# A change to a kernel

A Trainium2 kernel in raw Bass. Each change is traced through the code before it is run; then its result is given, and at the end why.

## The inputs

The reference program's inputs, by name, type and shape:

~~~text
x: float32 [8, 128, 128]
cond_8: float32 [8, 8]
L0_cond_W_base: float32 [128, 128]
L0_cond_b_base: float32 [128]
L0_cond_As: float32 [8, 16, 128]
L0_cond_Bs: float32 [8, 128, 16]
L0_ffn_router_w: float32 [8, 128]
L0_ffn_w1: float32 [8, 512, 128]
L0_ffn_b1: float32 [8, 512]
L0_ffn_w2: float32 [8, 128, 512]
L0_ffn_b2: float32 [8, 128]
L1_cond_W_up: float32 [8, 256, 128]
L1_cond_b_up: float32 [8, 256]
L1_cond_W_gate: float32 [8, 256, 128]
L1_cond_b_gate: float32 [8, 256]
L1_cond_W_down: float32 [8, 128, 256]
L1_cond_b_down: float32 [8, 128]
L1_ffn_Wg: float32 [128, 8]
L1_ffn_W1: float32 [8, 128, 512]
L1_ffn_b1: float32 [8, 512]
L1_ffn_W2: float32 [8, 512, 128]
L1_ffn_b2: float32 [8, 128]
~~~

## The kernel

This version passes the check below. Parts that the changes do not touch are left out, as marked.

~~~python
from contextlib import ExitStack
import numpy as np
import concourse.bass as bass
from concourse import mybir
P = 128
T, C = 1024, 128
NC = T // P
E = 8
R = 16
F = 512
NF = F // P
FW = F + NF
H = 256
# ... lines 14 to 27 stand in the diff
DIGITS = [float(NJ) ** -(s + 1) for s in range(6)] + [2.0 ** -25]
STEPS = len(DIGITS)
NEG = -3.0e38
F32 = mybir.dt.float32
BF16 = mybir.dt.bfloat16
I32 = mybir.dt.int32
I16 = mybir.dt.int16
U32 = mybir.dt.uint32
# ... lines 36 to 43 stand in the diff
    _n += _w
CONSTS = _n
BO, RT, CR, WB, LA, BB = 0, P, P + E, P + 2 * E, 2 * P + 2 * E, 3 * P + 2 * E
FIRST = BB + 1
B2R, C2R, CNR = 0, E * C, 2 * E * C
ROWS = CNR + NC * E
WU, WG, WD, BU, BG, BD = 0, H, 2 * H, 3 * H, 3 * H + 2, 3 * H + 4
CW = 3 * H + 5
def constants():
    t = np.zeros((P, CONSTS), np.float32)
    p = np.arange(P)
    def put(name, v):
        a, b = _AT[name]
        t[:, a:b] = v
    put("ident", np.eye(P))
    put("tri", p[:, None] < p[None, :])
# ... lines 60 to 70 stand in the diff
    return t
def adaln_moe(nc, xT, x, first, second, rows, w1, w2, cond_w, gate_w, v1, c1, v2, consts, out):
    with ExitStack() as ctx:
        def sb(name, shape, dt=F32):
            return ctx.enter_context(nc.sbuf_tensor(name, shape, dt))
        def sem(name):
            return ctx.enter_context(nc.semaphore(name))
        rows0 = nc.dram_tensor("rows0", (T, C), F32).ap()
        rows1 = nc.dram_tensor("rows1", (T, ROW), F32).ap()
        picked = nc.dram_tensor("picked", (K * T, C), F32).ap()
        plane = [nc.dram_tensor(f"plane{e}", (T, C), F32).ap() for e in range(PLANES)]
        bank = [ctx.enter_context(nc.psum_tensor(f"bank{i}", [P, 512], F32)) for i in range(8)]
        xT_sb = sb("xT_sb", [P, T])
# ... lines 84 to 90 left out
        bb_sb = first_sb[:, BB:BB + 1]
        b_sb = sb("b_sb", [P, C])
        w1_sb = sb("w1_sb", [P, E * FW])
        w2_sb = sb("w2_sb", [P, E * NF * C])
        b2_sb = sb("b2_sb", [P, E * C])
        cw_sb = sb("cw_sb", [P, NC, CW])
        gw_sb = sb("gw_sb", [P, P])
        v1_sb = sb("v1_sb", [P, E, F])
        c1_sb = sb("c1_sb", [P, E * NF])
# ... lines 100 to 114 stand in the diff
        m1s = sb("m1s", [P, NC, E])
        gmat = sb("gmat", [P, 2, NC, E])
        bsc = sb("bsc", [P, T])
        w_eff = sb("w_eff", [P, T])
        c_tok = sb("c_tok", [P, NC, C])
        lg = sb("lg", [P, NC, E])
        lg2 = sb("lg2", [P, NC, E])
        eq = sb("eq", [P, NC, E])
        top = sb("top", [P, K, NC])
# ... lines 124 to 152 stand in the diff
        dif2 = sb("dif2", [P, NC])
        scrap = sb("scrap", [P, 1])
        wt = sb("wt", [P, K, NC])
# ... lines 156 to 165 stand in the diff
        cols1 = xT_sb[:].bitcast(BF16).rearrange("p (s i) -> p s i", i=K * NC)
        zero = y0[:, 0:NC].rearrange("p c d -> p (c d)")
        iota_t = y0[:, NC:2 * NC].rearrange("p c d -> p (c d)")
        spread1h = [w2_sb[:, 2 * T:3 * T], w2_sb[:, 3 * T:4 * T],
                    y0[:, 2 * NC:3 * NC].rearrange("p c d -> p (c d)"), hT[:].rearrange("p r f -> p (r f)")]
        idx1f = sb("idx1f", [P, (E - PLANES) * NH])
        part = [(w1_sb, w2_sb)[e // 4][:, T * (e % 4):T * (e % 4) + T] for e in range(PLANES)]
# ... lines 173 to 175 left out
        cexp = sb("cexp", [1, NC], I32)
# ... lines 177 to 184 left out
        reached = bsc[:].bitcast(BF16)[:, 0:T]
# ... lines 186 to 195 left out
        half = sb("half", [P, NC * E], I16)
        loc1 = sb("loc1", [P, E, NC], I16)
        one1 = slot1h[:].rearrange("p s i -> p (s i)").rearrange("p (r s c) -> p r s c", r=2, c=NC)
        hlf1h = sb("hlf1h", [P, NC * E, NH], BF16)
# ... lines 200 to 212 stand in the diff
        cr2_ready, m1_ready, m1s_ready, g_ready, gmat_ready, logits = (sem(n) for n in (
            "cr2_ready", "m1_ready", "m1s_ready", "g_ready", "gmat_ready", "logits"))
        bsc_ready, w_summed, w_eff_ready, cols_ready = (sem(n) for n in (
            "bsc_ready", "w_summed", "w_eff_ready", "cols_ready"))
        hlf1h_ready, hlfv_ready = sem("hlf1h_ready"), [sem("hlfv_ready_0"), sem("hlfv_ready_1")]
# ... lines 218 to 225 stand in the diff
                             "y_ready", "y_kept", "scattered", "xa_ready"))
        PIECES = [(0, 1), (1, 4), (4, NC)]
        got_in = [sem(f"got_in_{h}") for h in range(len(PIECES))]
        x1_ready, x1_turned, x1T_ready, upgate, silu_ready, hid_ready, down, dT_ready = (sem(n) for n in (
            "x1_ready", "x1_turned", "x1T_ready", "upgate", "silu_ready", "hid_ready", "down", "dT_ready"))
        d_turned, row_ready, logits1, tanh_ready, scT_ready, s_turned, sc_ready, rows1_written = (sem(n) for n in (
            "d_turned", "row_ready", "logits1", "tanh_ready", "scT_ready", "s_turned", "sc_ready", "rows1_written"))
        enough_ready, counted, tau_ready, tau_spread, gteq_ready, prefix1, onehot1, slots1, idx1_ready = (sem(n) for n in (
            "enough_ready", "counted", "tau_ready", "tau_spread", "gteq_ready", "prefix1", "onehot1", "slots1", "idx1_ready"))
        gathered1 = [sem(f"gathered1_{e}") for e in range(E)]
        added = [sem(f"added_{e}") for e in range(E)]
        xg_turned, xgT_ready, h1_ready, h1T_ready, y1_ready, y1_kept, y1_sent = (sem(n) for n in (
            "xg_turned", "xgT_ready", "h1_ready", "h1T_ready", "y1_ready", "y1_kept", "y1_sent"))
        zero_ready, zeroed, out_ready, out_done = sem("zero_ready"), sem("zeroed"), sem("out_ready"), sem("out_done")
        part_in = [sem(f"part_in_{e}") for e in range(PLANES)]
# ... lines 241 to 258 stand in the diff
            def load(dst, src, s):
                sp.dma_start(dst, src).then_inc(s, 16)
            load(first_sb[:], first, in_first)
# ... lines 262 to 268 stand in the diff
            for g in range(2):
                sp.wait_ge(c_tok_ready, g + 1)
# ... lines 271 to 283 stand in the diff
                sp.wait_ge(x_turned, 2 * e + 2)
# ... lines 285 to 293 stand in the diff
            sp.wait_ge(x1_ready, NC)
            sp.wait_ge(zero_ready, 1)
            for e in range(PLANES):
                load(plane[e].rearrange("(p r) d -> p (r d)", p=P), zero, zeroed)
            sp.wait_ge(row_ready, NC)
            sp.wait_ge(sc_ready, 2)
            load(rows1.rearrange("(c p) d -> p c d", p=P), row[:], rows1_written)
            for e in range(PLANES):
                sp.wait_ge(added[e], 16 * NH)
                load(part[e].rearrange("p (c d) -> p c d", d=C), plane[e].rearrange("(c p) d -> p c d", p=P), part_in[e])
            for g in range(2):
                sp.wait_ge(out_ready, g + 1)
                load(out.rearrange("(c p) d -> p c d", p=P)[:, 4 * g:4 * g + 4], x1[:, 4 * g:4 * g + 4], out_done)
# ... lines 307 to 319 stand in the diff
                return bass.IndirectOffsetOnAxis(ap=idx[:, i:i + 1].bitcast(U32), axis=0)
            def gather(b):
                if b >= RING:
                    pool.wait_ge(x_turned, b - RING + 1)
# ... lines 324 to 361 stand in the diff
                      allow_small_or_imprecise_dtypes=True).then_inc(iota_ready, 1)
            def gather1(e):
                pool.wait_ge(idx1_ready, e + 1)
                for h in range(NH):
                    i = e * NH + h
                    pool.indirect_dma_start(out=xg[:, i], out_offset=None, in_=rows1,
                                            in_offset=rows_at(idx1, i)).then_inc(gathered1[e], 16)
            def add(e):
                for h in range(NH):
                    pool.wait_ge(y1_kept, NH * e + h + 1)
                    i = e * NH + h
                    pool.indirect_dma_start(out=plane[e], out_offset=rows_at(idx1, i), in_=y1[:, e % 2, h],
                                            in_offset=None).then_inc(added[e], 16)
            pool.wait_ge(hlf1h_ready, 1)
            pool.tensor_tensor(hlfv[:, :, :, 1], hlf1h[:].rearrange("p (c e) h -> p c e h", e=E),
                               const("cval").unsqueeze(2).unsqueeze(3).to_broadcast([P, NC, E, NH]), ALU.mult).then_inc(hlfv_ready[1], 1)
# ... lines 378 to 381 left out
            for e in range(PLANES):
                add(e)
# ... lines 384 to 386 left out
        def _(pe):
            ident = const("ident")
            def keep_warm(out_bank, n):
                for _ in range(n):
                    pe.matmul(out_bank[:], ones[:], ones[:].unsqueeze(1).to_broadcast([P, 4, P]), start=True, stop=True)
            pe.wait_ge(consts_ready, 1)
            keep_warm(bank[7], 6)
            pe.wait_ge(in_first, 16)
            pe.matmul(bank[0][:, 0:E], bT_sb, rt_sb, start=True, stop=True).then_inc(m1_ready, 1)
            keep_warm(bank[7], 1)
            rt_all = rt_sb.unsqueeze(1).to_broadcast([P, NC, E])
# ... lines 398 to 400 left out
            pe.matmul(bank[1][:, NC * E:2 * NC * E], bb_sb.to_broadcast([P, P]), rt_all, start=True, stop=True).then_inc(g_ready, 1)
            keep_warm(bank[7], 3)
            pe.wait_ge(in_xT, 16)
            pe.wait_ge(gmat_ready, 1)
            for c in range(NC):
                mm = pe.matmul(bank[4][:, E * c:E * c + E], xT_sb[:, P * c:P * c + P], gmat[:, 0, c], start=True, stop=True)
            mm.then_inc(logits, 1)
            pe.wait_ge(in_const, 16)
            for g in range(2):
                pe.matmul(bank[2 + g][:], wb_sb, ident.unsqueeze(1).to_broadcast([P, 4, P]), start=True, stop=False)
# ... lines 411 to 413 left out
            def project(g):
                pe.wait_ge(w_eff_ready, g + 1)
                for c in range(4 * g, 4 * g + 4):
# ... lines 417 to 478 stand in the diff
                pe.wait_ge(x1_ready, b + 1)
                if b >= 1:
                    pe.wait_ge(x1T_ready, b)
                pe.transpose(bank[0][:, 0:P], x1[:, b], ident).then_inc(x1_turned, 1)
            def up_gate(b):
# ... lines 484 to 486 left out
                for m in range(4):
                    mm = pe.matmul(bank[2 + b % 2][:, P * m:P * m + P], cw_sb[:, b, P * m:P * m + P], x1T[:, b % 2],
                                   start=True, stop=True)
                mm.then_inc(upgate, 1)
            def down1(b):
# ... lines 492 to 494 left out
                for h in range(2):
                    mm = pe.matmul(bank[4 + b % 2][:, 0:P], cw_sb[:, b, WD + P * h:WD + P * h + P],
                                   hid[:, b % 2, h], start=(h == 0), stop=(h == 1))
                mm.then_inc(down, 1)
            def turn_d(b):
# ... lines 500 to 502 left out
                pe.transpose(bank[6][:, 0:P], dT[:, P * b:P * b + P], ident).then_inc(d_turned, 1)
                mm = pe.matmul(bank[(7, 1)[b // 4]][:, P * (b % 4):P * (b % 4) + P], gw_sb[:], dT[:, P * b:P * b + P],
                               start=True, stop=True)
                if b % 4 == 3:
                    mm.then_inc(logits1, 1)
            pe.wait_ge(in_gw, 32)
# ... lines 509 to 517 left out
            for c in range(NC):
                if c % 4 == 0:
                    pe.wait_ge(scT_ready, c // 4 + 1)
                mm = pe.transpose(bank[2 + c // 4][:, P * (c % 4):P * (c % 4) + P], scT[:, P * c:P * c + P], ident)
                if c % 4 == 3:
                    mm.then_inc(s_turned, 1)
            for s in range(STEPS):
                pe.wait_ge(enough_ready, s + 1)
                pe.matmul(bank[4][:, 0:1], same[:], enough[:], start=True, stop=True).then_inc(counted, 1)
            pe.wait_ge(tau_ready, 1)
            pe.transpose(bank[5][:, 0:P], tau[:].to_broadcast([P, P]), ident).then_inc(tau_spread, 1)
# ... lines 529 to 535 left out
            pe.matmul(bank[3][:, 0:NC * E], tri[:], gteq[:, 1], start=False, stop=True).then_inc(prefix1, 1)
            def find_slots(e):
# ... lines 538 to 540 left out
                for c in range(NC):
                    mm = pe.matmul(bank[1][:, 0:2 * NH], one1[:, e % 2, :, c],
                                   hlfv[:, c, e].rearrange("p v h -> p (v h)"), start=(c == 0), stop=(c == NC - 1))
                mm.then_inc(slots1, 1)
            def turn_xg(e):
# ... lines 546 to 548 left out
                for h in range(NH):
                    mm = pe.transpose(bank[0][:, P * h:P * h + P], xg[:, e * NH + h, 0:C], ident)
                mm.then_inc(xg_turned, 1)
            def up1(e, h):
# ... lines 553 to 556 left out
                for f in range(2):
                    fc = 2 * h + f
                    mm = pe.matmul(bank[2 + u % 3][:, CAP * f:CAP * f + CAP], v1_sb[:, e, P * fc:P * fc + P],
                                   xgT[:, e % 2], start=True, stop=True)
                mm.then_inc(h1_ready, 1)
            def down_e(e):
                pe.wait_ge(h1T_ready, 4 * (e + 1))
                for h in range(NH):
                    if e >= 1:
                        pe.wait_ge(y1_ready, NH * (e - 1) + h + 1)
                    for f in range(NF):
                        mm = pe.matmul(bank[6 + h][:, 0:C], h1T[:, e % 2, f, P * h:P * h + P],
                                       v2_sb[:, e, f], start=(f == 0), stop=(f == NF - 1))
                    mm.then_inc(y1_sent, 1)
            def spread_out(e):
                for h in range(NH):
# ... lines 573 to 575 left out
                    for c in range(NC):
                        mm = pe.matmul(bank[(1, 5)[c // 4]][:, P * (c % 4):P * (c % 4) + P], spread1h[n][:, P * c:P * c + P],
                                       y1[:, e % 2, h], start=(n == 0 and c % 4 == 0), stop=(n == (E - PLANES) * NH - 1 and c % 4 == 3))
                        if n == (E - PLANES) * NH - 1 and c % 4 == 3:
                            mm.then_inc(summed, 1)
            pe.wait_ge(in_v, 16 * 2 * E)
# ... lines 582 to 610 left out
        def _(act):
            act.wait_ge(in_second, 16)
            act.wait_ge(cr2_ready, 1)
            for c in range(NC):
                act.activation(bsc[:, C * c:C * c + C], b_sb[:], ACT.Identity, scale=cr2[:, c:c + 1]).then_inc(bsc_ready, 1)
            act.wait_ge(in_const, 16)
            act.activation(cols0, const("iota").unsqueeze(2).to_broadcast([P, P, K * NC]), ACT.Copy).then_inc(cols_ready, 1)
# ... lines 618 to 623 left out
            act.wait_ge(blk1h_ready, 1)
            act.activation(blkv[:, :, 0], blk1h[:], ACT.Identity, scale=const("pcol")).then_inc(blkv_ready[0], 1)
            act.wait_ge(shift_ready, 1)
            act.activation(expd[:], shifted[:], ACT.Exp).then_inc(exp_ready, 1)
# ... lines 628 to 649 stand in the diff
                    act.wait_ge(upgate, b - 1)
                act.activation(x1T[:, b % 2], bank[0][:, 0:P], ACT.Copy).then_inc(x1T_ready, 1)
            def silu(b):
# ... lines 653 to 655 left out
                for h in range(2):
                    ins = act.activation(su[:, b % 2, h], bank[2 + b % 2][:, P * h:P * h + P], ACT.Silu,
                                         bias=cw_sb[:, b, BU + h:BU + h + 1])
                ins.then_inc(silu_ready, 1)
            def take_d(b):
                act.wait_ge(down, b + 1)
                act.activation(dT[:, P * b:P * b + P], bank[4 + b % 2][:, 0:P], ACT.Identity,
                               bias=cw_sb[:, b, BD:BD + 1]).then_inc(dT_ready, 1)
# ... lines 664 to 688 left out
            act.activation(hlfv[:, :, :, 0].rearrange("p c e h -> p (c e) h"), hlf1h[:], ACT.Identity,
                           scale=const("pcol")).then_inc(hlfv_ready[0], 1)
# ... lines 691 to 695 left out
            def gelu(e, h):
# ... lines 697 to 699 left out
                for f in range(2):
                    fc = 2 * h + f
                    act.activation(h1T[:, e % 2, fc], bank[2 + (2 * e + h) % 3][:, CAP * f:CAP * f + CAP],
                                   ACT.Gelu, bias=c1_sb[:, e * NF + fc:e * NF + fc + 1]).then_inc(h1T_ready, 1)
# ... lines 704 to 716 left out
        def _(v):
            done = [0]
            def link(ins):
                done[0] = done[0] + 1
                ins.then_inc(dve, 1)
                v.wait_ge(dve, done[0])
            def bc(ap, dim, n):
                return ap.unsqueeze(dim).to_broadcast([*ap.shape[:dim], n, *ap.shape[dim:]])
            def int_sum(out_ap, in_ap):
                with nc.allow_low_precision(reason="integers, exact in float32"):
                    return v.tensor_reduce(out_ap, in_ap, AX.X, ALU.add)
            v.memset(ones[:], 1.0).then_inc(consts_ready, 1)
            v.wait_ge(in_first, 16)
            v.tensor_scalar(cr2[:], cr_sb, LORA_SCALE, None, ALU.mult).then_inc(cr2_ready, 1)
            v.wait_ge(cr2_ready, 1)
            v.wait_ge(m1_ready, 1)
            v.tensor_tensor(m1s[:], bc(bank[0][:, 0:E], 1, NC), bc(cr2[:], 2, E), ALU.mult).then_inc(m1s_ready, 1)
            v.wait_ge(g_ready, 1)
            v.tensor_copy(gmat[:].rearrange("p v b e -> p (v b e)"), bank[1][:, 0:2 * NC * E]).then_inc(gmat_ready, 1)
            v.wait_ge(in_const, 16)
            v.tensor_copy(tri[:], const("tri"))
# ... lines 738 to 743 stand in the diff
                                 gmat[:, 1].rearrange("p c e -> p (c e)"), ALU.add))
            for k in range(K):
                src = (lg, lg2)[k]
                link(v.tensor_reduce(top[:, k], src[:], AX.X, ALU.max))
                link(v.tensor_tensor(eq[:], src[:], bc(top[:, k], 2, E), ALU.is_equal))
                link(v.tensor_tensor(eq[:], eq[:], bc(const("rev"), 1, NC), ALU.mult))
                link(v.tensor_reduce(mr[:], eq[:], AX.X, ALU.max))
                link(v.tensor_tensor(sel[:, k], eq[:], bc(mr[:], 2, E), ALU.is_equal))
# ... lines 752 to 806 stand in the diff
            link(v.tensor_scalar(den2[:], den2[:], 1.0, None, ALU.add))
            link(v.reciprocal(wt[:, 0], den2[:]))
            link(v.tensor_tensor(wt[:, 1], wt[:, 0], den[:], ALU.mult))
            v.wait_ge(in_x, 16)
            def add_first(c):
# ... lines 812 to 814 left out
                v.scalar_tensor_tensor(xa[:, c], got[:, 0, c], wt[:, 0, c:c + 1], x_sb[:, c], ALU.mult, ALU.add).then_inc(xa_ready, 1)
            def add_second(c):
                v.wait_ge(xa_ready, c + 1)
                v.scalar_tensor_tensor(x1[:, c], got[:, 1, c], wt[:, 1, c:c + 1], xa[:, c], ALU.mult, ALU.add).then_inc(x1_ready, 1)
            def gate_up(b):
# ... lines 820 to 822 left out
                for h in range(2):
                    ins = v.scalar_tensor_tensor(hid[:, b % 2, h], bank[2 + b % 2][:, P * (2 + h):P * (3 + h)],
                                                 cw_sb[:, b, BG + h:BG + h + 1], su[:, b % 2, h], ALU.add, ALU.mult)
                ins.then_inc(hid_ready, 1)
# ... lines 827 to 839 left out
            for g in range(2):
                v.wait_ge(tanh_ready, g + 1)
                v.tensor_scalar(scT[:, 512 * g:512 * g + 512], th[:, 512 * g:512 * g + 512], 1.0, 0.5, ALU.add,
                                ALU.mult).then_inc(scT_ready, 1)
            v.wait_ge(scT_ready, 2)
            steps = const("steps")
            for s in range(STEPS):
                now = thr[:] if s else steps[:, 0:1]
                link(v.tensor_scalar(reached, scT, now, None, ALU.is_ge, ALU.add, accum_out=count[:]))
                v.tensor_scalar(enough[:], count[:], float(CAP), None, ALU.is_ge).then_inc(enough_ready, 1)
# ... lines 850 to 855 left out
                ins = v.scalar_tensor_tensor(tau[:], bank[4][:, 0:1], DIGITS[s], tau[:], ALU.mult, ALU.add)
# ... lines 857 to 860 left out
            ins.then_inc(tau_ready, 1)
# ... lines 862 to 867 left out
            ins = v.tensor_tensor(at, sc[:], bc(tau_all, 1, NC), ALU.is_equal)
            ins.then_inc(gteq_ready, 1)
# ... lines 870 to 880 left out
            v.tensor_tensor(hlf1h[:], bc(iota[:, 0:NH], 1, NC * E), bc(half[:], 2, NH), ALU.is_equal).then_inc(hlf1h_ready, 1)
            def place(e):
                if e >= 2:
                    v.wait_ge(slots1, e - 1)
                v.tensor_tensor(one1[:, e % 2], cols1[:, :, 0:NC], bc(loc1[:, e], 1, P),
                                ALU.is_equal).then_inc(onehot1, 1)
# ... lines 887 to 890 left out
            def spread_rows():
# ... lines 892 to 894 left out
                for n in range((E - PLANES) * NH):
                    v.tensor_scalar(spread1h[n], iota_t, idx1f[:, n:n + 1], None, ALU.is_equal).then_inc(spread_ready, 1)
            def score(e, h):
# ... lines 898 to 900 left out
                v.tensor_tensor(yb[:, e % 2, h], bank[6 + h][:, 0:C], c2b_sb[:, e], ALU.add).then_inc(y1_ready, 1)
                v.wait_ge(y1_ready, NH * e + h + 1)
                v.tensor_scalar(y1[:, e % 2, h], yb[:, e % 2, h], xg[:, e * NH + h, C + e:C + e + 1], None,
                                ALU.mult).then_inc(y1_kept, 1)
            acc = x1[:].rearrange("p c d -> p (c d)")
# ... lines 906 to 911 stand in the diff
            place(E - 1)
            for e in range(E):
                for h in range(NH):
# ... lines 915 to 923 left out
            for g in range(2):
                v.wait_ge(summed, g + 1)
                v.tensor_tensor(acc[:, 512 * g:512 * g + 512], acc[:, 512 * g:512 * g + 512], bank[(1, 5)[g]][:],
                                ALU.add).then_inc(out_ready, 1)
def kernel(x, cond_8, L0_cond_W_base, L0_cond_b_base, L0_cond_As, L0_cond_Bs, L0_ffn_router_w, L0_ffn_w1,
# ... lines 929 to 932 left out
    a = np.asarray
    table = constants()
    xf = a(x).reshape(T, C)
    parts = (P, E, F // P, C)
# ... lines 937 to 940 left out
        a(L1_cond_b_down).reshape(E, P, 1)], axis=2)
# ... lines 942 to 972 left out
~~~

## The check

Each version is built for the chip and then run in the instruction-level simulator with its race detector on. The run must end, and the outputs must be finite and agree with the reference within bounds. A version can fail by a data race, a semaphore race, a deadlock, NaN or inf, wrong values, a read of memory that it has not written, or a refusal by the build. The simulator fills memory that was never written with NaN and refuses most reads of bytes that still belong to an earlier tile.

## Change 1, to the kernel above

~~~diff
--- before.py
+++ after.py
@@ -14,14 +14,10 @@
 K = 2
 LORA_SCALE = 32.0 / R
 RING = 4
-NB = K * T // P + E - 1
-MIN_BLOCKS = K * T // P
-MIN_GROUPS = MIN_BLOCKS // RING
-MAX_GROUPS = -(-NB // RING)
-NBP = MAX_GROUPS * RING
+NB = K * T // P
+NPAIR = NB + E - 1
 CAP = 256
 NH = CAP // P
-PAD = 4096
 ROW = C + E
 PLANES = 6
 NJ = P // E
@@ -36,8 +32,8 @@
 ALU = mybir.AluOpType
 ACT = mybir.ActivationFunctionType
 AX = mybir.AxisListType
-_WIDTHS = [("ident", P), ("tri", P), ("iota", P), ("rev", E), ("pcol", 1), ("blk0", E), ("lt", E * E),
-           ("dval", K * NC), ("cval", NC), ("same", P), ("steps", STEPS)]
+_WIDTHS = [("ident", P), ("tri", P), ("iota", P), ("rev", E), ("pcol", 1), ("lt", NC * E), ("le", E),
+           ("slotj", NPAIR), ("dval", K * NC), ("cval", NC), ("same", P), ("steps", STEPS)]
 _AT, _n = {}, 0
 for _name, _w in _WIDTHS:
     _AT[_name] = (_n, _n + _w)
@@ -60,11 +56,15 @@
     put("iota", p[None, :])
     put("rev", E - np.arange(E)[None, :])
     put("pcol", p[:, None])
-    put("blk0", P * np.arange(E)[None, :])
-    e = np.arange(E)
-    put("lt", (e[None, :] < e[:, None]).reshape(1, -1))
+    held = np.arange(NC * E) % E
+    _n = NC * E
+    a, b = _AT["lt"]
+    t[:_n, a:b] = held[:, None] < held[None, :]
+    a, b = _AT["le"]
+    t[:_n, a:b] = held[:, None] <= np.arange(E)[None, :]
+    put("slotj", P * np.arange(NPAIR)[None, :] + p[:, None])
     k, c = np.meshgrid(np.arange(K), np.arange(NC), indexing="ij")
-    put("dval", (P * c + T * k - PAD).reshape(1, -1))
+    put("dval", (P * c + T * k).reshape(1, -1))
     put("cval", P * np.arange(NC)[None, :])
     put("same", p[:, None] // NJ == p[None, :] // NJ)
     put("steps", (p[:, None] % NJ + 1) * np.array(DIGITS)[None, :])
@@ -100,15 +100,15 @@
         v2_sb = sb("v2_sb", [P, E, NF, C])
         c2b_sb = sb("c2b_sb", [P, E, C])
         cst = sb("cst", [P, CONSTS])
-        rows_in = v2_sb[0:1].rearrange("p e f c -> p (e f c)")[:, 0:ROWS]
-        b2_row = rows_in[:, B2R:B2R + E * C]
-        c2b_row = rows_in[:, C2R:C2R + E * C]
-        crow = rows_in[:, CNR:CNR + NC * E].rearrange("p (b e) -> p b e", e=E)
+        crow_sb = sb("crow_sb", [1, NC * E])
+        crow = crow_sb[:].rearrange("p (b e) -> p b e", e=E)
         def const(name):
             a, b = _AT[name]
             return cst[:, a:b]
         tri = sb("tri", [P, P], BF16)
         iota = sb("iota", [P, P], BF16)
+        ltle = sb("ltle", [P, NC * E + E], BF16)
+        held = sb("held", [P, 1], BF16)
         ones = sb("ones", [P, P], BF16)
         same = sb("same", [P, P], BF16)
         cr2 = sb("cr2", [P, NC])
@@ -124,29 +124,26 @@
         mr = sb("mr", [P, NC])
         sel = sb("sel", [P, K, NC, E])
         mask = sb("mask", [P, NC, E], BF16)
-        nbig = sb("nbig", [P, E, E])
-        nblk = sb("nblk", [P, E])
-        before = sb("before", [P, E, E])
-        cblk = sb("cblk", [P, E])
         cinc = sb("cinc", [P, E])
-        base = sb("base", [P, E])
-        pos = sb("pos", [P, NC, E])
+        cl = sb("cl", [P, E], I32)
+        cb = sb("cb", [P, E], I32)
+        passed = sb("passed", [P, E])
+        pairc = sb("pairc", [P, NPAIR, E])
+        pairx = sb("pairx", [P, NPAIR])
+        pairs_ = sb("pairs_", [P, NPAIR])
+        paire = sb("paire", [P, NPAIR])
+        pairm = sb("pairm", [P, NPAIR])
+        exi = sb("exi", [1, NPAIR], I32)
         psel = sb("psel", [P, K, NC, E])
         posk = sb("posk", [P, K * NC], I16)
         blk = sb("blk", [P, K * NC], I16)
         loc = sb("loc", [P, K * NC], I16)
         slot1h = sb("slot1h", [P, P, K * NC], BF16)
-        blk1h = sb("blk1h", [P, K * NC, NBP], BF16)
-        blkv = sb("blkv", [P, K * NC, 2, NBP], BF16)
-        idxf = sb("idxf", [P, NBP])
-        sidx = sb("sidx", [P, NBP], I32)
-        gidx = sb("gidx", [P, NBP], I32)
-        bexp = sb("bexp", [1, NBP, E])
-        bexf = sb("bexf", [1, NBP])
-        bexi = sb("bexi", [1, NBP], I32)
-        nall = sb("nall", [1, 1], I32)
-        extra = sb("extra", [1, 1], I32)
-        more = sb("more", [1, 1], I32)
+        blk1h = sb("blk1h", [P, K * NC, NB], BF16)
+        blkv = sb("blkv", [P, K * NC, 2, NB], BF16)
+        idxf = sb("idxf", [P, NB])
+        sidx = sb("sidx", [P, NB], I32)
+        gidx = sb("gidx", [P, NB], I32)
         shifted = sb("shifted", [P, NC, E])
         expd = sb("expd", [P, NC, E])
         zsum = sb("zsum", [P, NC])
@@ -156,10 +153,10 @@
         den = sb("den", [P, NC])
         den2 = sb("den2", [P, NC])
         xs = sb("xs", [P, RING, C])
-        xsT = sb("xsT", [P, 2, P])
         w1_now = sb("w1_now", [P, 2, FW])
         hT = sb("hT", [P, 2, F])
-        y0 = sb("y0", [P, NBP, C])
+        y0 = sb("y0", [P, 3 * NC, C])
+        yt = sb("yt", [P, 2, C])
         got = sb("got", [P, K, NC, C])
         xa = bsc[:].rearrange("p (c d) -> p c d", c=NC)
         cols0 = y0[:, 0:NC].rearrange("p c d -> p (c d)").bitcast(BF16).rearrange("p (s i) -> p s i", i=K * NC)
@@ -200,13 +197,14 @@
         hlfv = sb("hlfv", [P, NC, E, 2, NH], BF16)
         idx1 = sb("idx1", [P, E * NH], I32)
         xg = sb("xg", [P, E * NH, ROW])
+        xsT = xg[:].rearrange("p i r -> p (i r)")[:, 0:NB * P]
         xgT = sb("xgT", [P, 2, CAP])
         h1T = sb("h1T", [P, 2, NF, CAP])
         yb = sb("yb", [P, 2, NH, C])
         y1 = sb("y1", [P, 2, NH, C])
         in_first, in_xT, in_const, in_second, in_w1, in_w2, in_x, in_cw = (sem(n) for n in (
             "in_first", "in_xT", "in_const", "in_second", "in_w1", "in_w2", "in_x", "in_cw"))
-        in_gw, in_v, in_rows, spread = sem("in_gw"), sem("in_v"), sem("in_rows"), sem("spread")
+        in_gw, in_v, in_crow, in_b2, in_c2b = sem("in_gw"), sem("in_v"), sem("in_crow"), sem("in_b2"), sem("in_c2b")
         dve = sem("dve_steps")
         consts_ready = sem("consts_ready")
         cexp_ready = sem("cexp_ready")
@@ -218,8 +216,10 @@
         blk1h_ready, blkv_ready = sem("blk1h_ready"), [sem("blkv_ready_0"), sem("blkv_ready_1")]
         projected, c_tok_ready, rows0_written = sem("projected"), sem("c_tok_ready"), sem("rows0_written")
         mask_ready, prefix, onehots, slots = (sem(n) for n in ("mask_ready", "prefix", "onehots", "slots"))
-        idx_ready, bexp_ready, shift_ready, exp_ready = (sem(n) for n in (
-            "idx_ready", "bexp_ready", "shift_ready", "exp_ready"))
+        idx_ready, exi_ready, shift_ready, exp_ready = (sem(n) for n in (
+            "idx_ready", "exi_ready", "shift_ready", "exp_ready"))
+        held_in, held_ready, sidx_ready, pairm_ready, y0_cleared, yt_ready = (sem(n) for n in (
+            "held_in", "held_ready", "sidx_ready", "pairm_ready", "y0_cleared", "yt_ready"))
         gathered = [sem(f"gathered_{q}") for q in range(RING)]
         x_turned, xsT_ready, w1_now_ready, h_ready, hT_ready, y_ready, y_kept, scattered, xa_ready = (
             sem(n) for n in ("x_turned", "xsT_ready", "w1_now_ready", "h_ready", "hT_ready",
@@ -241,18 +241,6 @@
         iota_ready, spread_ready, summed = sem("iota_ready"), sem("spread_ready"), sem("summed")
         AHEAD = 4
         GATHERS_AHEAD = 5
-        def run_blocks(eng, groups, stages):
-            def step(k, q, first, last=0):
-                for i, work in stages:
-                    if first >= i >= last:
-                        work(k - i, (q - i) % RING, first - i)
-            for k in range(RING):
-                step(k, k, k)
-            with eng.Fori(1, groups) as g:
-                for q in range(RING):
-                    step(RING * g + q, q, NBP)
-            for j in range(max(i for i, _ in stages)):
-                step(groups * RING + j, j, NBP, last=j + 1)
         block = ctx.enter_context(nc.Block())
         @block.sync
         def _(sp):
@@ -262,7 +250,7 @@
             load(xT_sb[:], xT, in_xT)
             load(cst[:], consts, in_const)
             load(b_sb[:], second, in_second)
-            load(rows_in, rows, in_rows)
+            load(crow_sb[:], rows[:, CNR:CNR + NC * E], in_crow)
             load(w1_sb[:], w1, in_w1)
             W2H = 6 * NF * C
             load(w2_sb[:, 0:W2H], w2[:, 0:W2H], in_w2)
@@ -271,13 +259,13 @@
                 load(rows0.rearrange("(c p) d -> p c d", p=P)[:, 4 * g:4 * g + 4], c_tok[:, 4 * g:4 * g + 4],
                      rows0_written)
             load(w2_sb[:, W2H:], w2[:, W2H:], in_w2)
+            load(b2_sb[:], rows[:, B2R:B2R + E * C].to_broadcast([P, E * C]), in_b2)
             def load_cond(b):
                 e = sp.value_load(cexp[0:1, b:b + 1], min_val=0, max_val=E - 1)
                 load(cw_sb[:, b], cond_w[bass.ds(e, 1)].rearrange("o p w -> (o p) w"), in_cw)
             load(gw_sb[:], gate_w, in_gw)
             load(c1_sb[:], c1, in_gw)
             sp.wait_ge(cexp_ready, 1)
-            sp.wait_ge(spread, 2)
             for e in range(E):
                 sp.wait_ge(x_turned, 2 * e + 1)
                 load_cond(e)
@@ -285,9 +273,8 @@
                 load(v1_sb[:, e], v1[:, e * F:(e + 1) * F], in_v)
                 load(v2_sb[:, e].rearrange("p f c -> p (f c)"), v2[:, e * NF * C:(e + 1) * NF * C], in_v)
             load(x_sb[:], x.rearrange("(c p) d -> p c d", p=P), in_x)
-            sp.wait_ge(bexp_ready, 1)
-            blocks = sp.value_load(extra[0:1, 0:1], min_val=0, max_val=NB - MIN_BLOCKS) + MIN_BLOCKS
-            sp.wait_ge(scattered, blocks * 16)
+            load(c2b_sb[:].rearrange("p e c -> p (e c)"), rows[:, C2R:C2R + E * C].to_broadcast([P, E * C]), in_c2b)
+            sp.wait_ge(scattered, NB * 16)
             for h, (c0, c1_) in enumerate(PIECES):
                 for k in range(K):
                     load(got[:, k, c0:c1_], picked.rearrange("(k c p) d -> k p c d", p=P, k=K)[k, :, c0:c1_], got_in[h])
@@ -307,13 +294,6 @@
             sp.wait_ge(out_done, 32)
         @block.gpsimd
         def _(pool):
-            pool.wait_ge(in_rows, 16)
-            pool.partition_broadcast(b2_sb[:], b2_row).then_inc(spread, 1)
-            pool.partition_broadcast(c2b_sb[:].rearrange("p e c -> p (e c)"), c2b_row).then_inc(spread, 1)
-            pool.wait_ge(in_const, 16)
-            pool.wait_ge(blk1h_ready, 1)
-            pool.tensor_tensor(blkv[:, :, 1], blk1h[:], const("dval").unsqueeze(2).to_broadcast([P, K * NC, NBP]),
-                               ALU.mult).then_inc(blkv_ready[1], 1)
             pool.wait_ge(idx_ready, 1)
             pool.wait_ge(rows0_written, 32)
             def rows_at(idx, i):
@@ -324,38 +304,18 @@
                 pool.indirect_dma_start(out=xs[:, b % RING], out_offset=None, in_=rows0,
                                         in_offset=rows_at(gidx, b)).then_inc(gathered[b % RING], 16)
             def scatter(b):
-                pool.wait_ge(y_kept, b + 1)
-                pool.indirect_dma_start(out=picked, out_offset=rows_at(sidx, b), in_=y0[:, b], in_offset=None,
-                                        bounds_check=K * T - 1, oob_is_err=False).then_inc(scattered, 16)
-            LAG = 6
-            def move_group(g):
-                for b in range(RING * g, RING * g + RING):
-                    gather(b)
-                    if b >= LAG:
-                        scatter(b - LAG)
-            def scatter_rest(b, end):
-                if b < end:
-                    with pool.If(blocks > b):
-                        scatter(b)
-                        scatter_rest(b + 1, end)
-            def move_rest(g):
-                def last():
-                    for b in range(RING * g - LAG, max(MIN_BLOCKS, RING * (g - 1) + 1)):
-                        scatter(b)
-                    scatter_rest(max(MIN_BLOCKS, RING * (g - 1) + 1), RING * g)
-                if g == MAX_GROUPS:
-                    last()
-                    return
-                with pool.If(blocks > RING * g):
-                    move_group(g)
-                    move_rest(g + 1)
-                with pool.Else():
-                    last()
-            for g in range(MIN_GROUPS):
-                move_group(g)
-            pool.wait_ge(bexp_ready, 1)
-            blocks = pool.value_load(extra[0:1, 0:1], min_val=0, max_val=NB - MIN_BLOCKS) + MIN_BLOCKS
-            move_rest(MIN_GROUPS)
+                pool.wait_ge(y_kept, min(b + E, NPAIR))
+                pool.indirect_dma_start(out=picked, out_offset=rows_at(sidx, b), in_=y0[:, b],
+                                        in_offset=None).then_inc(scattered, 16)
+            LAG = 13
+            for b in range(NB):
+                gather(b)
+                if b == LAG:
+                    pool.wait_ge(sidx_ready, 1)
+                if b >= LAG:
+                    scatter(b - LAG)
+            for b in range(NB - LAG, NB):
+                scatter(b)
             pool.wait_ge(got_in[0], 32)
             pool.memset(zero, 0.0).then_inc(zero_ready, 1)
             pool.iota(iota_t, [[1, T]], base=0, channel_multiplier=0,
@@ -417,62 +377,68 @@
                     mm = pe.matmul(bank[5 + g][:, P * (c % 4):P * (c % 4) + P], xT_sb[:, P * c:P * c + P],
                                    w_eff[:, P * c:P * c + P], start=True, stop=True)
                 mm.then_inc(projected, 1)
-            def running_counts(out_ap, m, width):
-                pe.matmul(out_ap[:, 0:width], tri[:], m[:, 0:width], start=True, stop=True)
+            def running_counts(out_ap, m, width, last=True):
+                pe.matmul(out_ap[:, 0:NC * width], tri[:], m[:, 0:NC * width], start=True, stop=False)
                 for d in range(1, NC):
                     pe.matmul(out_ap[:, d * width:NC * width], ones[:], m[:, 0:(NC - d) * width],
-                              start=(d == 1), stop=False)
-                pe.matmul(out_ap[:, width:NC * width], tri[:], m[:, width:NC * width], start=False, stop=True)
-            def totals(out_ap, m, width):
-                for c in range(NC):
-                    mm = pe.matmul(out_ap, ones[:], m[:, c * width:(c + 1) * width], start=(c == 0), stop=(c == NC - 1))
-                return mm
+                              start=False, stop=last and d == NC - 1)
             sum_weights(0)
             sum_weights(1)
             pe.wait_ge(mask_ready, 1)
             m0 = mask[:].rearrange("p c e -> p (c e)")
-            running_counts(bank[7][:, 0:NC * E], m0, E)
-            totals(bank[0][:, 0:E], m0, E).then_inc(prefix, 1)
+            pe.matmul(bank[0][0:NC * E, 0:1], m0, ones[:, 0:1], start=True, stop=True).then_inc(held_in, 1)
+            running_counts(bank[7][:, 0:NC * E], m0, E, last=False)
+            pe.wait_ge(held_ready, 1)
+            held_all = held[0:NC * E].to_broadcast([NC * E, P])
+            pe.matmul(bank[7][:, 0:NC * E], held_all, ltle[0:NC * E, 0:NC * E], start=False, stop=True)
+            pe.matmul(bank[0][:, 0:E], held_all, ltle[0:NC * E, NC * E:NC * E + E], start=True, stop=True).then_inc(prefix, 1)
             project(0)
             project(1)
-            keep_warm(bank[3], 8)
+            keep_warm(bank[3], 3)
             for blkv_part in blkv_ready:
                 pe.wait_ge(blkv_part, 1)
             pe.wait_ge(onehots, 1)
             for i in range(K * NC):
-                mm = pe.matmul(bank[1][:, 0:2 * NBP], slot1h[:, :, i], blkv[:, i].rearrange("p v b -> p (v b)"),
+                mm = pe.matmul(bank[1][:, 0:2 * NB], slot1h[:, :, i], blkv[:, i].rearrange("p v b -> p (v b)"),
                                start=(i == 0), stop=(i == K * NC - 1))
             mm.then_inc(slots, 1)
-            keep_warm(bank[0], 12)
-            pe.wait_ge(bexp_ready, 1)
-            groups = pe.value_load(more[0:1, 0:1], min_val=0, max_val=MAX_GROUPS - MIN_GROUPS) + MIN_GROUPS
-            pe.wait_ge(in_w2, 32)
-            def turn_x(k, q, n):
-                pe.wait_ge(gathered[q], (k - q) * (16 // RING) + 16)
-                if n >= 2:
-                    pe.wait_ge(xsT_ready, k - 1)
-                pe.transpose(bank[q % 2][:, 0:P], xs[:, q], ident).then_inc(x_turned, 1)
-            def up(k, q, n):
-                pe.wait_ge(w1_now_ready, k + 1)
-                pe.wait_ge(xsT_ready, k + 1)
-                if n >= 2:
-                    pe.wait_ge(hT_ready, k - 1)
+            keep_warm(bank[3], 9)
+            def turn_x(b):
+                pe.wait_ge(gathered[b % RING], 16 * (b // RING) + 16)
+                if b >= 2:
+                    pe.wait_ge(xsT_ready, b - 1)
+                pe.transpose(bank[b % 2][:, 0:P], xs[:, b % RING], ident).then_inc(x_turned, 1)
+            expert = {}
+            def up(j):
+                pe.wait_ge(w1_now_ready, j + 1)
+                pe.wait_ge(xsT_ready, min(j, NB - 1) + 1)
+                if j >= 2:
+                    pe.wait_ge(hT_ready, j - 1)
+                e = expert[j] = pe.value_load(exi[0:1, j:j + 1], min_val=max(0, j - NB + 1), max_val=min(j, E - 1))
                 for f in range(NF):
-                    mm = pe.matmul(bank[2 + q % 2][:, P * f:P * f + P], w1_now[:, q % 2, P * f:P * f + P], xsT[:, q % 2],
-                                   start=True, stop=True)
+                    mm = pe.matmul(bank[2 + j % 2][:, P * f:P * f + P], w1_now[:, j % 2, P * f:P * f + P],
+                                   xsT[:, bass.ds((j - e) * P, P)], start=True, stop=True)
                 mm.then_inc(h_ready, 1)
-            def down0(k, q, n):
-                e = pe.value_load(bexi[0:1, bass.ds(k, 1)], min_val=0, max_val=E - 1)
-                pe.wait_ge(hT_ready, k + 1)
-                if n >= 2:
-                    pe.wait_ge(y_kept, k - 1)
+            def down0(j):
+                e = expert[j]
+                pe.wait_ge(hT_ready, j + 1)
+                if j >= 2:
+                    pe.wait_ge(yt_ready, j - 1)
                 for f in range(NF):
-                    mm = pe.matmul(bank[6 + q % 2][:, 0:C], hT[:, q % 2, P * f:P * f + P],
+                    mm = pe.matmul(bank[6 + j % 2][:, 0:C], hT[:, j % 2, P * f:P * f + P],
                                    w2_sb[:, bass.ds(e * (NF * C) + f * C, C)], start=(f == 0), stop=(f == NF - 1))
                 mm.then_inc(y_ready, 1)
-            run_blocks(pe, groups, [(0, turn_x), (1, up), (2, down0)])
-            blocks = pe.value_load(extra[0:1, 0:1], min_val=0, max_val=NB - MIN_BLOCKS) + MIN_BLOCKS
-            pe.wait_ge(scattered, blocks * 16)
+            pe.wait_ge(exi_ready, 1)
+            for j in range(NPAIR + 2):
+                if j < NB:
+                    turn_x(j)
+                if 0 <= j - 1 < NPAIR:
+                    up(j - 1)
+                if j == 2:
+                    pe.wait_ge(in_w2, 32)
+                if 0 <= j - 2 < NPAIR:
+                    down0(j - 2)
+            pe.wait_ge(scattered, NB * 16)
             keep_warm(bank[0], 12)
             pe.wait_ge(in_cw, 16 * NC)
             def turn_x1(b):
@@ -628,22 +594,22 @@
             act.activation(den[:], dif2[:], ACT.Exp).then_inc(exp_ready, 1)
             act.activation(scrap[:], bb_sb, ACT.Silu)
             act.activation(cols1, const("iota").unsqueeze(2).to_broadcast([P, P, K * NC]), ACT.Copy).then_inc(cols_ready, 1)
-            def take_x(k, q, n):
-                act.wait_ge(x_turned, k + 1)
-                if n >= 2:
-                    act.wait_ge(h_ready, k - 1)
-                act.activation(xsT[:, q % 2], bank[q % 2][:, 0:P], ACT.Identity, bias=bb_sb).then_inc(xsT_ready, 1)
-            def take_h(k, q, n):
-                act.wait_ge(h_ready, k + 1)
-                if n >= 2:
-                    act.wait_ge(y_ready, k - 1)
+            def take_x(b):
+                act.wait_ge(x_turned, b + 1)
+                act.activation(xsT[:, P * b:P * b + P], bank[b % 2][:, 0:P], ACT.Identity, bias=bb_sb).then_inc(xsT_ready, 1)
+            def take_h(j):
+                act.wait_ge(h_ready, j + 1)
+                if j >= 2:
+                    act.wait_ge(y_ready, j - 1)
                 for f in range(NF):
-                    ins = act.activation(hT[:, q % 2, P * f:P * f + P], bank[2 + q % 2][:, P * f:P * f + P], ACT.Relu,
-                                         bias=w1_now[:, q % 2, F + f:F + f + 1])
+                    ins = act.activation(hT[:, j % 2, P * f:P * f + P], bank[2 + j % 2][:, P * f:P * f + P], ACT.Relu,
+                                         bias=w1_now[:, j % 2, F + f:F + f + 1])
                 ins.then_inc(hT_ready, 1)
-            act.wait_ge(bexp_ready, 1)
-            groups = act.value_load(more[0:1, 0:1], min_val=0, max_val=MAX_GROUPS - MIN_GROUPS) + MIN_GROUPS
-            run_blocks(act, groups, [(0, take_x), (1, take_h)])
+            for j in range(NPAIR + 1):
+                if j < NB:
+                    take_x(j)
+                if 0 <= j - 1 < NPAIR:
+                    take_h(j - 1)
             def take_x1(b):
                 act.wait_ge(x1_turned, b + 1)
                 if b >= 2:
@@ -738,6 +704,7 @@
             v.tensor_copy(same[:], const("same"))
             v.memset(tau[:], 0.0)
             v.tensor_copy(iota[:], const("iota"))
+            v.tensor_copy(ltle[:], cst[:, _AT["lt"][0]:_AT["le"][1]])
             v.wait_ge(gmat_ready, 1)
             v.wait_ge(logits, 1)
             link(v.tensor_tensor(lg[:].rearrange("p c e -> p (c e)"), bank[4][:, 0:NC * E],
@@ -752,55 +719,71 @@
                 if k == 0:
                     link(v.scalar_tensor_tensor(lg2[:], sel[:, 0], NEG, lg[:], ALU.mult, ALU.add))
             v.tensor_tensor(mask[:], sel[:, 0], sel[:, 1], ALU.add).then_inc(mask_ready, 1)
+            v.wait_ge(held_in, 1)
+            v.tensor_copy(held[0:NC * E], bank[0][0:NC * E, 0:1]).then_inc(held_ready, 1)
             v.tensor_tensor(dif2[:], top[:, 1], top[:, 0], ALU.subtract)
             v.tensor_tensor(shifted[:], lg[:], bc(top[:, 0], 2, E), ALU.subtract).then_inc(shift_ready, 1)
             v.wait_ge(prefix, 1)
-            link(v.tensor_tensor(nbig[:], bc(bank[0][:, 0:E], 2, E), bc(const("blk0"), 1, E), ALU.is_gt))
-            link(v.tensor_reduce(nblk[:], nbig[:], AX.X, ALU.add))
-            link(v.tensor_tensor(before[:], bc(nblk[:], 1, E), const("lt").rearrange("p (a b) -> p a b", b=E), ALU.mult))
-            link(v.tensor_reduce(cblk[:], before[:], AX.X, ALU.add))
-            link(v.tensor_scalar(base[:], cblk[:], float(P), None, ALU.mult))
-            link(v.tensor_tensor(pos[:], bank[7][:, 0:NC * E].rearrange("p (c e) -> p c e", e=E), bc(base[:], 1, NC), ALU.add))
-            for k in range(K):
-                v.tensor_tensor(psel[:, k], sel[:, k], pos[:], ALU.mult)
-            link(v.tensor_tensor(cinc[:], cblk[:], nblk[:], ALU.add))
+            pos = bank[7][:, 0:NC * E].rearrange("p (c e) -> p c e", e=E)
+            link(v.tensor_tensor(psel[:], sel[:], bc(pos, 1, K), ALU.mult))
             link(int_sum(posk[:], psel[:].rearrange("p k c e -> p (k c) e")))
             v.tensor_scalar(blk[:], posk[:], 7, None, ALU.logical_shift_right)
             link(v.tensor_scalar(loc[:], posk[:], P - 1, None, ALU.bitwise_and))
-            v.tensor_tensor(blk1h[:], bc(iota[:, 0:NBP], 1, K * NC), bc(blk[:], 2, NBP), ALU.is_equal).then_inc(blk1h_ready, 1)
+            v.tensor_tensor(blk1h[:], bc(iota[:, 0:NB], 1, K * NC), bc(blk[:], 2, NB), ALU.is_equal).then_inc(blk1h_ready, 1)
+            v.wait_ge(blk1h_ready, 1)
+            v.tensor_tensor(blkv[:, :, 1], blk1h[:], bc(const("dval"), 2, NB), ALU.mult).then_inc(blkv_ready[1], 1)
             v.wait_ge(cols_ready, 1)
             v.tensor_tensor(slot1h[:], cols0, bc(loc[:], 1, P), ALU.is_equal).then_inc(onehots, 1)
-            link(v.tensor_tensor(bexp[:], bc(cinc[0:1], 1, NBP), bc(iota[0:1, 0:NBP], 2, E), ALU.is_le))
-            v.tensor_reduce(bexf[:], bexp[:], AX.X, ALU.add)
-            v.tensor_scalar(nall[:], cinc[0:1, E - 1:E], float(RING - 1 - RING * MIN_GROUPS), None, ALU.add)
+            link(v.tensor_copy(cinc[:], bank[0][:, 0:E]))
+            link(v.tensor_scalar(cl[:], cinc[:], float(K * T - 1), None, ALU.min))
+            link(v.tensor_scalar(cb[:], cl[:], 7, None, ALU.logical_shift_right))
+            link(v.tensor_tensor(passed[:], cb[:], const("iota")[:, 0:E], ALU.add))
+            link(v.tensor_tensor(pairc[:], bc(passed[:], 1, NPAIR), bc(const("iota")[:, 0:NPAIR], 2, E), ALU.is_lt))
+            link(v.tensor_reduce(pairx[:], pairc[:], AX.X, ALU.add))
+            v.tensor_copy(exi[:], pairx[0:1]).then_inc(exi_ready, 1)
             v.wait_ge(slots, 1)
-            link(v.tensor_reduce(idxf[:], bank[1][:, 0:2 * NBP].rearrange("p (v b) -> p b v", v=2), AX.X, ALU.add))
-            link(v.tensor_scalar(sidx[:], idxf[:], float(PAD), None, ALU.add))
+            link(v.tensor_reduce(idxf[:], bank[1][:, 0:2 * NB].rearrange("p (v b) -> p b v", v=2), AX.X, ALU.add))
+            v.tensor_copy(sidx[:], idxf[:]).then_inc(sidx_ready, 1)
+            v.wait_ge(sidx_ready, 1)
             v.tensor_scalar(gidx[:], sidx[:], T - 1, None, ALU.bitwise_and).then_inc(idx_ready, 1)
-            v.tensor_scalar(more[:], nall[:], 2, None, ALU.logical_shift_right)
-            v.tensor_scalar(extra[:], cinc[0:1, E - 1:E], float(-MIN_BLOCKS), None, ALU.add)
-            v.tensor_scalar(bexi[:], bexf[:], float(E - 1), None, ALU.min).then_inc(bexp_ready, 1)
-            v.wait_ge(in_rows, 16)
+            expert = {}
+            def take_w1(j):
+                e = expert[j] = v.value_load(exi[0:1, j:j + 1], min_val=max(0, j - NB + 1), max_val=min(j, E - 1))
+                if j >= 2:
+                    v.wait_ge(hT_ready, j - 1)
+                v.tensor_copy(w1_now[:, j % 2], w1_sb[:, bass.ds(e * FW, FW)]).then_inc(w1_now_ready, 1)
+            v.wait_ge(exi_ready, 1)
+            v.wait_ge(in_w1, 16)
+            take_w1(0)
+            take_w1(1)
+            v.memset(y0[:, 0:NB], 0.0).then_inc(y0_cleared, 1)
+            link(v.scalar_tensor_tensor(pairs_[:], pairx[:], float(-P), const("slotj"), ALU.mult, ALU.add))
+            link(v.tensor_tensor(pairc[:], bc(cinc[:], 1, NPAIR), bc(pairs_[:], 2, E), ALU.is_le))
+            link(v.tensor_reduce(paire[:], pairc[:], AX.X, ALU.add))
+            v.tensor_tensor(pairm[:], paire[:], pairx[:], ALU.is_equal).then_inc(pairm_ready, 1)
+            v.wait_ge(in_crow, 16)
             link(v.tensor_reduce(cmax[:], crow, AX.X, ALU.max))
             link(v.tensor_tensor(carg[:], crow, bc(cmax[:], 2, E), ALU.is_equal))
             link(v.tensor_tensor(carg[:], carg[:], bc(const("rev")[0:1], 1, NC), ALU.mult))
             link(v.tensor_reduce(cmax[:], carg[:], AX.X, ALU.max))
             v.tensor_scalar(cexp[:], cmax[:], -1.0, float(E), ALU.mult, ALU.add).then_inc(cexp_ready, 1)
-            v.wait_ge(spread, 2)
-            v.wait_ge(in_w1, 16)
-            def take_w1(k, q, n):
-                e = v.value_load(bexi[0:1, bass.ds(k, 1)], min_val=0, max_val=E - 1)
-                if n >= 2:
-                    v.wait_ge(hT_ready, k - 1)
-                v.tensor_copy(w1_now[:, q % 2], w1_sb[:, bass.ds(e * FW, FW)]).then_inc(w1_now_ready, 1)
-            def add_b2(k, q, n):
-                e = v.value_load(bexi[0:1, bass.ds(k, 1)], min_val=0, max_val=E - 1)
-                v.wait_ge(y_ready, k + 1)
-                v.tensor_tensor(y0[:, bass.ds(k, 1)].rearrange("p o c -> p (o c)"), bank[6 + q % 2][:, 0:C],
-                                b2_sb[:, bass.ds(e * C, C)], ALU.add).then_inc(y_kept, 1)
-            v.wait_ge(bexp_ready, 1)
-            groups = v.value_load(more[0:1, 0:1], min_val=0, max_val=MAX_GROUPS - MIN_GROUPS) + MIN_GROUPS
-            run_blocks(v, groups, [(0, take_w1), (2, add_b2)])
+            def keep(j):
+                e = expert[j]
+                v.wait_ge(y_ready, j + 1)
+                v.tensor_tensor(yt[:, j % 2], bank[6 + j % 2][:, 0:C], b2_sb[:, bass.ds(e * C, C)],
+                                ALU.add).then_inc(yt_ready, 1)
+                v.wait_ge(yt_ready, j + 1)
+                if j:
+                    v.wait_ge(y_kept, j)
+                at_b = y0[:, bass.ds(j - e, 1)].rearrange("p o c -> p (o c)")
+                v.scalar_tensor_tensor(at_b, yt[:, j % 2], pairm[:, j:j + 1], at_b, ALU.mult, ALU.add).then_inc(y_kept, 1)
+            v.wait_ge(in_b2, 16)
+            v.wait_ge(y0_cleared, 1)
+            v.wait_ge(pairm_ready, 1)
+            for j in range(2, NPAIR + 2):
+                if j < NPAIR:
+                    take_w1(j)
+                keep(j - 2)
             v.wait_ge(exp_ready, 2)
             link(v.tensor_reduce(zsum[:], expd[:], AX.X, ALU.add))
             link(v.scalar_tensor_tensor(den2[:], zsum[:], 1e-9, den[:], ALU.mult, ALU.add))
@@ -906,6 +889,7 @@
             def take_part(e):
                 v.wait_ge(part_in[e], 16)
                 link(v.tensor_tensor(acc, acc, part[e], ALU.add))
+            v.wait_ge(in_c2b, 16)
             for e in range(E - 1):
                 place(e)
                 index(e)
~~~

### Trace

1. The hunks in order.
- Constants: NB=16, NPAIR=23; `PAD`, `NBP` and the group counts go.
- Table: `blk0` goes; `lt` is 64 wide, `le` 8, `slotj` 23; `dval` loses `PAD`.
- SBUF: `rows_in` becomes `crow_sb`; adds `ltle`, `held`, the pair tensors, `exi`, `yt`; `xsT` becomes a view of `xg`; `y0` is [P,24,C].
- Semaphores: `in_crow`, `in_b2`, `in_c2b`, `held_in`, `held_ready`, `sidx_ready`, `exi_ready`, `pairm_ready`, `y0_cleared`, `yt_ready`. `run_blocks` goes.
- SP: broadcast loads of `b2_sb`, `c2b_sb`; fixed `scattered` target 256.
- Pool: broadcasts, `blkv` product and branches go; fixed gathers and scatters, LAG 13.
- PE: `held` counts in bank 0, base added in bank 7, 23 unrolled pairs.
- ACT: `take_x` writes 16 separate blocks of `xsT`; `take_h` over 23.
- DVE: new positions, pair map, masked accumulation into `y0`, `in_c2b` wait.

2. Table. `t[:_n, a:b] = held[:, None] < held[None, :]` is 64x64 into a width of NC*E=64; `le` is 64x8. They are adjacent in `_WIDTHS`, so `cst[:, _AT["lt"][0]:_AT["le"][1]]` is 72 columns, equal to `ltle`. `slotj` is 128j+p over 23 columns. `dval` peaks at 1024+896=1920=15*128, exact in bf16. The shapes close.

3. Space. Added bytes per partition: `crow_sb` 256, `ltle` 144, `pairc` 736, `yt` 1024, smaller ones about 700. Removed: `bexp` 768, `xsT` 1024, the `blk1h`/`blkv` shrink 768, `nbig`+`before` 512, `pos` 256, others about 400. The footprint shrinks.

4. Counts. `bank[0][0:64, 0:1] = m0.T @ ones[:,0:1]` gives tokens per (c,e), at most 128 and exact in bf16. `held_in` releases the DVE copy; PE waits `held_ready` before writing bank 0 again, while `running_counts` writes only bank 7. Is the bank 7 group sound? The first matmul covers all 64 columns with `start=True`; later ones have `start=False` on subsets, and the base matmul ends the group. The Trainium skill's PSUM page says only the first may clear the bits, which holds. Column n receives tri counts, earlier chunks d=1..7, and the sum over experts below n%8: an exclusive global slot in 0..2047. Bank 0 then gets inclusive totals through `le`. `ltle` is copied by DVE before `mask` and `held`, so `held_ready` covers it. K=64 on both operands starts at partition 0, and the step-0 stationary operand has the form of `bb_sb.to_broadcast`.

5. Does PE overwrite bank 0 or 7 before DVE reads? DVE waits `prefix`, reads bank 7 in `psel`, later bank 0 in `cinc`. After `prefix` PE writes banks 5, 6, 3, 1. Both `keep_warm` calls now use bank 3, whose weights were consumed since `project(1)` waits `w_eff_ready` 2. Bank 0 is next written by `turn_x(0)`, after `exi_ready`, which follows the linked `cinc` copy. Bank 1 is rewritten by `turn_x(1)` after a gather, thus after `idx_ready` and the `idxf` read.

6. Indices. `psel` multiplies `sel` by one PSUM input with a step-0 K dimension: three free dimensions and only one PSUM tensor. `blkv[:, :, 1]` waits `blk1h_ready`; ACT writes the disjoint v=0 half, and PE waits both. All 2048 slots are filled, so `sidx` is a permutation of 0..2047; dropping the bounds check leaves no index outside. `gidx` waits `sidx_ready`.

7. Pair map. `cb[e] = min(cinc,2047)>>7`, `passed = cb+e`, `pairx[j] = #{passed<j}`. At j=0 the count is 0. At j=22, `passed[7]=15+7=22` is not below 22, so e is at most 7. An expert index below j-15 would mean a block above 15; `passed[e] <= 15+e` rules it out, so `min_val=max(0,j-15)` holds. Example: `cinc[0]=256` gives cb=2; pairs 0,1,2 are expert 0 on blocks 0..2, and pair 3 is expert 1 on block 2. Pair 2 owns no slot: `paire` counts `cinc<=256`, giving at least 1, unequal to 0, so the mask is 0. Pair 3 fills the block. An empty expert gets one fully masked pair. Each slot is added once.

8. `y0` aliasing. `cols0` lies in `y0[:,0:8]`. ACT wrote it before `cols_ready`; DVE reads it in `slot1h`, then clears `y0[:,0:16]` later, behind the wait of the linked `cinc` copy, which follows `slot1h` on DVE and so covers that read. The first `keep` waits `y0_cleared` and `pairm_ready`. `keep(j)` waits `yt_ready` j+1 and `y_kept` j, so the read-modify-write of one block by consecutive pairs is ordered by semaphore, as the Trainium skill's VectorE page requires for a same-engine read after write.

9. Scatter. Block b receives pairs with j=b+e, so the last is at most b+7, and `min(b + E, NPAIR)` is met after it: scatter(0) at 8, scatter(15) at 23. A later pair j>=b+8 lands on j-7>=b+1 or above, so no write meets a scatter's read. `zero` and `iota_t` overwrite `y0` after `got_in[0]`, which follows `scattered` 256.

10. Could Pool stall with LAG 13? At b=13, `gather(13)` needs `x_turned` 10, then `scatter(0)` needs 8 kept pairs. Pair 7 is computed at PE step 9, needing only gathers through 9. `scatter(2)` after `gather(15)` needs 10 kept, PE step 11, needing gathers through 11. After that all gathers are issued. No cycle.

11. The PE, ACT and DVE pipeline. First trips: `take_w1(0)` and `take_w1(1)` come before any `keep`; PE step 1 has `turn_x(1)`, `up(0)`; step 2 has `turn_x(2)` with `xsT_ready` 1, `up(1)`, `down0(0)`. Middle j=10: `up(9)` needs `w1_now_ready` 10, issued after `keep(6)`, needing `y_ready` 7 from step 8. `down0(8)` needs `yt_ready` 7 from `keep(6)`. `take_h(9)` needs `y_ready` 8 from step 9. Last: step 22 runs `up(21)` and `down0(20)`, step 23 `up(22)` and `down0(21)`, step 24 `down0(22)`; DVE reaches `keep(22)` at 24. All closed. `w1_now[j%2]` is refilled after `hT_ready` j-1, so PE and ACT readers have ended.

12. `xsT` in `xg`: 16*136=2176 columns against 2048 used. `up(j)` reads block j-e<=min(j,15) after `xsT_ready` min(j,15)+1. `gather1` overwrites `xg` only after `idx1_ready`, which DVE gives long after its last `keep`, itself downstream of PE's last `up`.

13. Removed waits. `spread` disappears with its broadcasts; `b2_sb` is now awaited by `in_b2`, `c2b_sb` by `in_c2b`, `crow_sb` by `in_crow`. SP waits `cexp_ready`, which DVE gives before any `keep`; the `b2_sb` load is issued before that wait. `x_turned` reaches 16, as SP's last 2*7+2 asks. `v2_sb` no longer holds the rows, so its loads need no release. The DRAM source broadcast repeats only a source, which the Trainium skill's DMA page permits.

14. Remaining build question: unrolled `value_load` results and `j - e` expressions. At most three experts are live per engine, with bounds inside 0..15 blocks. Nothing printed shows a refusal, and register limits are not printed.

15. Forecast: no fault was found. The riskiest new access is Pool's scatter of `y0[:, b]` beside DVE's accumulation at a register-held block, closed by `pool.wait_ge(y_kept, min(b + E, NPAIR))`. Residual doubt is builder handling of the many register values and omitted lines.

Verdict before the run: it passes the check (chance of passing: 83 in 100).

### Result

The version passed the check. It also gave the right result on a Trainium2 chip.

## Why change 1 passed

A near version failed with a data race:

~~~text
PsumBankConflict: PSUM bank conflict (core 0): DVE READ(bank0) and the earlier PE WRITE(bank0) both use PSUM bank 0, partitions 0-31, and nothing orders them: the earlier instruction is PE instruction #74 and engine DVE is only synchronized with PE instructions through #64.
Prior Instruction I-581 :  PE Matmult wait:S[gathered_0]>=16 out=[dt.float32@bank0_set:[[512, 128], [1, 128]]] in=[dt.float32@cst_set:[[647, 128], [1, 128]], dt.float32@xs_set:[[512, 128], [1, 128]]] start_tensor_calc=True stop_tensor_calc=True is_transpose=True tile_size=(128, 128) tile_position=(0, 0)  update:S[x_turned]++1
[cut]
~~~

From that version to this one:

~~~diff
--- before.py
+++ after.py
@@ -125,4 +125,5 @@
         sel = sb("sel", [P, K, NC, E])
         mask = sb("mask", [P, NC, E], BF16)
+        cinc = sb("cinc", [P, E])
         cl = sb("cl", [P, E], I32)
         cb = sb("cb", [P, E], I32)
@@ -734,5 +735,6 @@
             v.wait_ge(cols_ready, 1)
             v.tensor_tensor(slot1h[:], cols0, bc(loc[:], 1, P), ALU.is_equal).then_inc(onehots, 1)
-            link(v.tensor_scalar(cl[:], bank[0][:, 0:E], float(K * T - 1), None, ALU.min))
+            link(v.tensor_copy(cinc[:], bank[0][:, 0:E]))
+            link(v.tensor_scalar(cl[:], cinc[:], float(K * T - 1), None, ALU.min))
             link(v.tensor_scalar(cb[:], cl[:], 7, None, ALU.logical_shift_right))
             link(v.tensor_tensor(passed[:], cb[:], const("iota")[:, 0:E], ALU.add))
@@ -757,5 +759,5 @@
             v.memset(y0[:, 0:NB], 0.0).then_inc(y0_cleared, 1)
             link(v.scalar_tensor_tensor(pairs_[:], pairx[:], float(-P), const("slotj"), ALU.mult, ALU.add))
-            link(v.tensor_tensor(pairc[:], bc(bank[0][:, 0:E], 1, NPAIR), bc(pairs_[:], 2, E), ALU.is_le))
+            link(v.tensor_tensor(pairc[:], bc(cinc[:], 1, NPAIR), bc(pairs_[:], 2, E), ALU.is_le))
             link(v.tensor_reduce(paire[:], pairc[:], AX.X, ALU.add))
             v.tensor_tensor(pairm[:], paire[:], pairx[:], ALU.is_equal).then_inc(pairm_ready, 1)
~~~

The easiest break is bank 0. PE leaves the inclusive expert totals in `bank[0][:, 0:E]` and signals `prefix`. The totals are needed twice: for `cl`, before `exi_ready`, and for the mask `pairc`, after it. PE passes `pe.wait_ge(exi_ready, 1)` and then `turn_x(0)` transposes into `bank[0][:, 0:P]`.

`link(v.tensor_copy(cinc[:], bank[0][:, 0:E]))` completes before the increment of `exi_ready`, and both later uses read `cinc` in SBUF. No DVE read of the totals in bank 0 remains after the release.

The near version kept the totals in PSUM. Its first read, into `cl`, was linked ahead of `exi_ready`, but its second, `bc(bank[0][:, 0:E], 1, NPAIR)` into `pairc`, came after it. The message's earlier write is a transpose waiting for `S[gathered_0]>=16` and incrementing `x_turned`, which is `turn_x(0)`. The cut message does not print the DVE instruction; it is likely that `pairc` read. DVE was synchronized with PE only through #64, and the transpose is #74.

The deciding rule, from the message and the PSUM page, is that two engines' accesses to one bank and quadrant must be ordered. Overwritten totals would also spoil `pairm`; that effect on a chip was not run.

The trace in hindsight. The forecast was right. Step 5 decided it: "Bank 0 is next written by `turn_x(0)`, after `exi_ready`, which follows the linked `cinc` copy". That is the order the near version lacked, although the step did not mention the later `pairc` use that makes the copy necessary.

The recount agrees on 2048 of 2176 columns in `xsT`, 23 pairs, and scatter targets of 8 for block 0 and 23 for block 15.

Step 12's order of `idx1_ready` rests partly on the left-out body of `index`. Step 14's doubt about register values was a guess about the builder; the passing build settles it for this program. The chip result also supports the value path.

To carry over. When a result in PSUM is read on both sides of a semaphore that lets another engine reuse its bank, check every later read, and that a copy to SBUF completes before the release and serves those reads.
